# A change to a kernel

A Trainium2 kernel in raw Bass. Each change is traced through the code before it is run; then its result is given, and at the end why.

## The inputs

From the reference program:

~~~python
kernel_name = 'mk_seq_postln_d1_jaxref_r8_7a7bdb'
~~~

The reference program's inputs, by name, type and shape:

~~~text
L0_attn_x: float32 [4, 1024, 128]
L0_attn_time_decay: float32 [128]
L0_attn_time_first: float32 [128]
L0_attn_time_mix_k: float32 [1, 1, 128]
L0_attn_time_mix_v: float32 [1, 1, 128]
L0_attn_time_mix_r: float32 [1, 1, 128]
L0_attn_W_key: float32 [128, 128]
L0_attn_W_value: float32 [128, 128]
L0_attn_W_receptance: float32 [128, 128]
L0_attn_W_output: float32 [128, 128]
L0_ffn_centroids: float32 [8, 128]
L0_ffn_routing_bias: float32 [8]
L0_ffn_Wfc_r: float32 [8, 512, 128]
L0_ffn_Wproj_r: float32 [8, 128, 512]
L0_ffn_Wfc_sh: float32 [2, 512, 128]
L0_ffn_Wproj_sh: float32 [2, 128, 512]
~~~

## The kernel

This version passes the check below. Parts that the changes do not touch are left out, as marked.

~~~python
from contextlib import ExitStack
import numpy as np
import concourse.bass as bass
from concourse import mybir
ALU = mybir.AluOpType
ACT = mybir.ActivationFunctionType
AX_X = mybir.AxisListType.X
F32 = mybir.dt.float32
F16 = mybir.dt.float16
I32 = mybir.dt.int32
U32 = mybir.dt.uint32
P = 128
B, T, C = 4, 1024, 128
TOKENS = B * T
CH = 512
TILES = CH // P
CHUNKS = TOKENS // CH
HALVES = T // CH
NT = TOKENS // P
E = 8
NS = 2
TOP_K = 2
FF = 512
FC = FF // P
SF = NS * FC
UT = 256
UH = UT // P
CAP = TOKENS + UT
ROW = 2 * C + 2
DUMP = E * CAP
UNITS = (TOP_K * TOKENS + E * (UT - 1)) // UT
RING = 4
BODY = 2 * RING
assert (UNITS + 1) % BODY == 0
EXPERT_BITS = E.bit_length() - 1
EPS = 1e-5
NEWTON = 3
SW = 64.0
SX = 64.0
SH = 16.0
K_ID, K_I8, K_EB, K_EN, K_IU, K_END = np.cumsum([0, P, TILES * E, E, E, UNITS]).tolist()
class Chunk:
    def __init__(self, half, par):
        self.half, self.par, self.n = half, par, half * 2 + par
class Unit:
    def __init__(self, g, j):
        self.g, self.j = g, j
        self.n = g * BODY + (j - 1)
        self.buf = (j - 1) % RING
        self.turn = g * (BODY // RING) + (j - 1) // RING
        self.first = isinstance(g, int) and self.n < RING
    def back(self, k):
        return Unit(self.g, self.j - k)
FIRST_UNITS = [Unit(0, j) for j in range(1, BODY)]
LAST_UNIT = Unit((UNITS + 1) // BODY - 1, BODY - 1)
PASSES = (UNITS + 1) // BODY
LAST0, LAST1 = (Chunk(CHUNKS // 2 - 1, i) for i in range(2))
def build(nc, xT, w_att, vecs, w_sh, w_rt, cent, bias, kf, kh, kid, out):
    ctx = ExitStack()
    with ctx:
        def sb(name, shape, dt=F32):
            return ctx.enter_context(nc.sbuf_tensor(name, shape, dt))
        def sem(name):
            return ctx.enter_context(nc.semaphore(name))
        sorted_x = nc.dram_tensor("sorted_x", (DUMP + UT, ROW), F16, kind="Internal").ap()
        routed_y = nc.dram_tensor("routed_y", (TOKENS * TOP_K, C), F32, kind="Internal").ap()
# ... lines 67 to 73 left out
        before = half_consts[:, P:2 * P]
# ... lines 75 to 178 left out
        ps = ctx.enter_context(nc.psum_tensor("ps", [P, 8, 512], F32))
        K, V, R, ATT = (ps[:, i, :] for i in range(4))
        HID = [hid[i // 2][:, i % 2 * CH:(i % 2 + 1) * CH] for i in range(4)]
        TR = ps[:, 4, :].bitcast(F16).rearrange("p (s n) -> p s n", s=2)
        FCB = [ps[:, 5 + i, :] for i in range(2)]
        Y = ps[:, 7, :]
        LOGIT = ps[:, 3, 0:TILES * E]
        RANK = ps[:, 2, 64:64 + TILES * E]
        TOTAL = ps[:, 2, 128:128 + E]
        FCU = [ps[:, 2 * i:2 * i + 2, :].rearrange("p b n -> p (b n)") for i in range(2)]
        TRU = [ps[:, 4 + i, 0:UT].bitcast(F16).rearrange("p (s n) -> p s n", s=2) for i in range(2)]
        YU = [ps[:, 6 + i, 0:UH * C] for i in range(2)]
# ... lines 191 to 290 left out
            def load_chunk(c):
                first = isinstance(c.half, int) and c.half == 0
                if not first:
                    sp.wait_ge(att_ready, c.n - 1)
                src = xT[:, bass.ds(c.half, 1), c.par * CH:c.par * CH + CH + 1]
                sp.dma_start(xt[c.par][:, :], src.rearrange("p a n -> p (a n)")).then_inc(xt_in[c.par], 16)
                if not first:
                    sp.wait_ge(w_low, c.n - 1)
                sp.dma_start(stage[c.par][:, :],
                             w_rt[bass.ds(c.n, 1), :, :].rearrange("a p n -> (a p) n")).then_inc(stage_in[c.par], 16)
# ... lines 301 to 320 left out
            def load_unit(u):
                r = sp.value_load(unit_row[0:1, bass.ds(u.n, 1)], min_val=0, max_val=DUMP)
                if not u.first:
                    sp.wait_ge(u_turned, u.n - RING + 1)
                    sp.wait_ge(u_ids, u.n - RING + 1)
                sp.dma_start(xs[u.buf][:, :, :],
                             sorted_x[bass.ds(r, UT), :].rearrange("(j p) w -> p j w", p=P)).then_inc(xs_in[u.buf], 16)
# ... lines 328 to 350 left out
            def mix_x(c, i, bank, ready):
                nc.tensor.matmul(bank, att_w[:, i, 0, :], xt[c.par][:, 1:CH + 1], start=True, stop=False)
                nc.tensor.matmul(bank, att_w[:, i, 1, :], xt[c.par][:, 0:CH], start=False, stop=True).then_inc(ready, 1)
            def turn(c):
                pe.wait_ge(rows_done, c.n + 1)
                for s in range(2):
                    for t in range(TILES):
                        mm = nc.tensor.transpose(TR[:, s, t * P:(t + 1) * P], rows[c.par][:, t, s * C:(s + 1) * C], ident_h)
                mm.then_inc(turned, 1)
            def route(c):
                pe.wait_ge(x1t_done, c.n + 1)
                for t in range(TILES):
                    for i, (s, w) in enumerate(((0, 0), (0, 1), (1, 0))):
                        mm = nc.tensor.matmul(LOGIT[:, t * E:(t + 1) * E], x1t[c.par][:, s, t * P:(t + 1) * P], cent_w[:, w, :],
                                              start=(t == 0 and i == 0), stop=(i == 2), skip_group_check=True)
                mm.then_inc(logit_ready, 1)
            def rank(c):
                pe.wait_ge(chosen_done, c.n + 1)
                for t in range(TILES):
                    for s in range(t + 1):
                        nc.tensor.matmul(RANK[:, t * E:(t + 1) * E], before if s == t else ones_h, chosen[:, s * E:(s + 1) * E],
                                         start=(t == 0), stop=(s == t), skip_group_check=True)
                for s in range(TILES):
                    mm = nc.tensor.matmul(TOTAL, ones_h, chosen[:, s * E:(s + 1) * E], start=False, stop=(s == TILES - 1),
                                          skip_group_check=True)
                mm.then_inc(rank_ready, 1)
            def shared_fc(c, f):
                n = c.n * SF + f
                if not (isinstance(n, int) and n < 2):
                    pe.wait_ge(hid_done, n - 1)
                for i, (w, s) in enumerate(((0, 0), (0, 1), (1, 0))):
                    mm = nc.tensor.matmul(FCB[f % 2], sh_w[:, w, f * P:(f + 1) * P], x1t[c.par][:, s, :],
                                          start=(i == 0), stop=(i == 2))
                mm.then_inc(fc_ready, 1)
            def shared_proj(c, f):
                if f == 0 and not (isinstance(c.n, int) and c.n == 0):
                    pe.wait_ge(base_done, c.n)
                pe.wait_ge(hid_done, c.n * SF + f + 1)
                for t in range(TILES):
                    mm = nc.tensor.matmul(Y[:, t * C:(t + 1) * C], HID[f % 4][:, t * P:(t + 1) * P], sh_raw[:, 1, f * P:(f + 1) * P],
                                          start=(f == 0 and t == 0), stop=(f == SF - 1), skip_group_check=True)
                mm.then_inc(proj_done, 1)
            def attend_out(c):
                pe.wait_ge(gated_done, c.n + 1)
                for t in range(TILES):
                    o = ATT[:, t * P:(t + 1) * P]
                    nc.tensor.matmul(o, gated[:, t * P:(t + 1) * P], att_raw[:, 3, :], start=(t == 0), stop=False, skip_group_check=True)
                    mm = nc.tensor.matmul(o, xt[c.par][:, 1 + t * P:1 + (t + 1) * P], ident, start=False, stop=True,
                                          skip_group_check=True)
                mm.then_inc(att_ready, 1)
            def step(c, q, n):
                if q is not None:
                    route(q)
                for f in range(SF + 1):
                    if q is not None and f < SF:
                        shared_fc(q, f)
                    if f == 1 and n is not None:
                        mix_k(n)
                    if q is not None:
                        if f == 1 and c is None:
                            rank(q)
                        if f > 0:
                            shared_proj(q, f - 1)
                        if f == 4 and c is not None:
                            rank(q)
                    if f == 5 and c is not None:
                        attend_out(c)
                if n is not None:
                    mix_x(n, 1, V, v_ready)
                if c is not None:
                    turn(c)
                if n is not None:
                    if q is not None:
                        pe.wait_ge(taken_done, q.n + 1)
                    mix_x(n, 2, R, r_ready)
            def mix_k(c):
                pe.wait_ge(xt_in[c.par], c.half * 16 + 16)
                if not (isinstance(c.n, int) and c.n == 0):
                    pe.wait_ge(diff_done, c.n * 2)
                mix_x(c, 0, K, k_ready)
# ... lines 431 to 446 left out
            def unit_turn(u):
                pe.wait_ge(xs_in[u.buf], (u.turn + 1) * 16)
                if not (isinstance(u.n, int) and u.n < 2):
                    pe.wait_ge(u_xt, u.n - 1)
                for s in range(2):
                    for k in range(UH):
                        mm = nc.tensor.transpose(TRU[u.buf % 2][:, s, k * P:(k + 1) * P], xs[u.buf][:, k, s * C:(s + 1) * C], ident_h)
                mm.then_inc(u_turned, 1)
            def experts_of(n):
                words = nc.values_load_multi_w_load_instructions(
                    codes[0:1, bass.ds(n, 1), :].rearrange("p a n -> p (a n)"), engines=[mybir.EngineType.PE],
                    min_val=0, max_val=E ** (RING + 1) - 1)[1]
                return [(words[0] >> (EXPERT_BITS * i)) & (E - 1) for i in range(RING + 1)] + \
                       [(words[1] >> (EXPERT_BITS * i)) & (E - 1) for i in range(1, RING + 1)]
            def expert_weights(e, s, layer):
                return rt_w[:, bass.ds(e, 1), s, layer * FF:(layer + 1) * FF].rearrange("p a n -> p (a n)")
            def unit_fc(u, e):
                b = u.buf % 2
                w = [expert_weights(e, s, 0) for s in range(2)]
                pe.wait_ge(u_xt, u.n + 1)
                for f in range(FC):
                    if f % 2 == 0 and not (isinstance(u.n, int) and u.n < 2):
                        pe.wait_ge(u_hid, u.n * 2 - 3 + f // 2)
                    for i, (a, s) in enumerate(((0, 0), (0, 1), (1, 0))):
                        mm = nc.tensor.matmul(FCU[b][:, f * UT:(f + 1) * UT], w[a][:, f * P:(f + 1) * P], x1t[b][:, s, 0:UT],
                                              start=(f % 2 == 0 and i == 0), stop=(i == 2), skip_group_check=True)
                    if f % 2 == 1:
                        mm.then_inc(u_fc, 1)
            def unit_proj(u, e):
                b = u.buf % 2
                w = [expert_weights(e, s, 1) for s in range(2)]
                if not (isinstance(u.n, int) and u.n < 2):
                    pe.wait_ge(u_ys, u.n - 1)
                for f in range(FC):
                    if f % 2 == 0:
                        pe.wait_ge(u_hidl, u.n * 2 + 1 + f // 2)
                    for k in range(UH):
                        h = [x[b][:, f * UT + k * P:f * UT + (k + 1) * P] for x in (hid_h, hid_l)]
                        for i, (s, a) in enumerate(((0, 0), (0, 1), (1, 0))):
                            mm = nc.tensor.matmul(YU[b][:, k * C:(k + 1) * C], h[s], w[a][:, f * P:(f + 1) * P],
                                                  start=(f == 0 and k == 0 and i == 0), stop=(f == FC - 1 and i == 2),
                                                  skip_group_check=True)
                mm.then_inc(u_y, 1)
            pe.wait_ge(base_done, CHUNKS)
            pe.wait_ge(taken_done, CHUNKS)
            pe.wait_ge(w_low, E)
            pe.wait_ge(table_ready, 1)
            e = experts_of(0)
            unit_turn(FIRST_UNITS[0])
            for n, u in enumerate(FIRST_UNITS[1:], 1):
                unit_turn(u)
                unit_fc(u.back(1), e[n - 1])
                if n > 1:
                    unit_proj(u.back(2), e[n - 2])
            with pe.Fori(1, PASSES) as g:
                e = experts_of(g * BODY - 3)
                for j in range(BODY):
                    u = Unit(g, j)
                    unit_turn(u)
                    unit_fc(u.back(1), e[j + 1])
                    unit_proj(u.back(2), e[j])
            e = experts_of(UNITS - 2)
            unit_fc(LAST_UNIT, e[1])
            unit_proj(LAST_UNIT.back(1), e[0])
            unit_proj(LAST_UNIT, e[1])
        @block.scalar
        def _(act):
            def relus(c):
                act.wait_ge(diff_done, c.n * 2 + 2)
                nc.scalar.activation(relu[:, 0, :, :], diff[:, :, :], ACT.Relu).then_inc(relu_done, 1)
                nc.scalar.activation(relu[:, 1, :, :], diff[:, :, :], ACT.Relu, scale=-1.0).then_inc(relu_done, 1)
            def exps(c):
                act.wait_ge(relu_done, c.n * 2 + 2)
                nc.scalar.activation(expd[:, :, 0, :], relu[:, :, 0, :], ACT.Exp, scale=-1.0).then_inc(exp_state, 1)
                nc.scalar.activation(expd[:, :, 1, :], relu[:, :, 1, :], ACT.Exp, scale=-1.0).then_inc(exp_out, 1)
            def gates(c):
                act.wait_ge(r_ready, c.n + 1)
                nc.scalar.activation(exp_r[:, :], R, ACT.Exp, scale=-1.0).then_inc(gate_done, 1)
            def high_weights(c):
                act.wait_ge(stage_in[c.par], c.half * 16 + 16)
                nc.scalar.activation(rt_w[:, bass.ds(c.n, 1), 0, :].rearrange("p a n -> p (a n)"), stage[c.par][:, :],
                                     ACT.Copy, scale=SW).then_inc(w_high, 1)
            def normalise(c):
                act.wait_ge(norm_done, c.n * 2 + 2)
                for t in range(TILES):
                    nc.scalar.activation(x1[c.par][:, t, :], ATT[:, t * P:(t + 1) * P], ACT.Identity,
                                         bias=shift[:, t:t + 1], scale=rstd[:, t:t + 1]).then_inc(x1_done, 1)
            def copy_turned(c):
                act.wait_ge(turned, c.n + 1)
                nc.scalar.activation(x1t[c.par][:, :, :], TR, ACT.Copy).then_inc(x1t_done, 1)
            def squash(c):
                act.wait_ge(logits_done, c.n * 2 + 2)
                nc.scalar.activation(exps_l[:, :, :], logits[:, :, :], ACT.Exp, scale=-1.0).then_inc(expl_done, 1)
            def shared_gelu(c, f):
                n = c.n * SF + f
                act.wait_ge(fc_ready, n + 1)
                if not (isinstance(n, int) and n < 4):
                    act.wait_ge(proj_done, n - 3)
                nc.scalar.activation(HID[f % 4], FCB[f % 2], ACT.Gelu, scale=1.0 / (SW * SX)).then_inc(hid_done, 1)
            def step(c, q, n):
                if q is not None:
                    squash(q)
                    shared_gelu(q, 0)
                    shared_gelu(q, 1)
                if c is not None:
                    high_weights(c)
                if q is not None:
                    for f in range(2, SF - 1):
                        shared_gelu(q, f)
                if n is not None:
                    relus(n)
                if q is not None:
                    shared_gelu(q, SF - 1)
                if c is not None:
                    normalise(c)
                if n is not None:
                    exps(n)
                if c is not None:
                    copy_turned(c)
                if n is not None:
                    gates(n)
            act.wait_ge(att_in, 32)
            nc.scalar.activation(decay[:, :], vec[:, 0:1], ACT.Exp).then_inc(decay_done, 1)
            relus(Chunk(0, 0))
            exps(Chunk(0, 0))
            gates(Chunk(0, 0))
            step(Chunk(0, 0), None, Chunk(0, 1))
            step(Chunk(0, 1), Chunk(0, 0), Chunk(1, 0))
            with act.Fori(1, CHUNKS // 2 - 1) as h:
                step(Chunk(h, 0), Chunk(h - 1, 1), Chunk(h, 1))
                step(Chunk(h, 1), Chunk(h, 0), Chunk(h + 1, 0))
            step(LAST0, Chunk(CHUNKS // 2 - 2, 1), LAST1)
            step(LAST1, LAST0, None)
            step(None, LAST1, None)
            act.wait_ge(gap_done, CHUNKS)
            nc.scalar.activation(gap_e[:, :], gap[:, :], ACT.Exp, scale=-1.0).then_inc(gapt_done, 1)
            def unit_xt(u):
                act.wait_ge(u_turned, u.n + 1)
                if not (isinstance(u.n, int) and u.n < 2):
                    act.wait_ge(u_fc, u.n * 2 - 2)
                nc.scalar.activation(x1t[u.buf % 2][:, :, 0:UT], TRU[u.buf % 2], ACT.Copy).then_inc(u_xt, 1)
            def unit_gelu(u):
                b = u.buf % 2
                for h in range(2):
                    part = slice(h * 2 * UT, (h + 1) * 2 * UT)
                    act.wait_ge(u_fc, u.n * 2 + 1 + h)
                    if not (isinstance(u.n, int) and u.n < 2):
                        act.wait_ge(u_hidl, u.n * 2 - 3 + h)
                    nc.scalar.activation(hid[b][:, part], FCU[b][:, part], ACT.Gelu, scale=1.0 / (SW * SX)).then_inc(u_hid, 1)
            def unit_y(u):
                act.wait_ge(u_y, u.n + 1)
                if not u.first:
                    act.wait_ge(y_out[u.buf], u.turn * (16 * UH))
                nc.scalar.activation(ys[u.buf][:, :, :], YU[u.buf % 2], ACT.Copy, scale=1.0 / (SW * SH)).then_inc(u_ys, 1)
            act.wait_ge(hid_done, CHUNKS * SF)
            act.wait_ge(proj_done, CHUNKS * SF)
            unit_xt(FIRST_UNITS[0])
            for u in FIRST_UNITS[1:]:
                unit_xt(u)
                unit_gelu(u.back(1))
                if u.n > 1:
                    unit_y(u.back(2))
            with act.Fori(1, PASSES) as g:
                for j in range(BODY):
                    u = Unit(g, j)
                    unit_xt(u)
                    unit_gelu(u.back(1))
                    unit_y(u.back(2))
            unit_gelu(LAST_UNIT)
            unit_y(LAST_UNIT.back(1))
            unit_y(LAST_UNIT)
            def roots(n):
                act.wait_ge(f_var, n + 1)
                nc.scalar.activation(root[:, :], var_e[:, :], ACT.Sqrt).then_inc(f_root, 1)
            def finish(n, i):
                act.wait_ge(f_norm, n * 2 + 2)
                k = n * 2 + i
                if k >= 4:
                    act.wait_ge(stored[k % 4], k // 4 * 16)
                for t in range(TILES):
                    j = i * TILES + t
                    nc.scalar.activation(fin[k % 4][:, t, :], total[n][:, j, :], ACT.Identity,
                                         bias=f_shift[n % 2][:, j:j + 1], scale=f_rstd[n % 2][:, j:j + 1]).then_inc(fin_done, 1)
            roots(0)
            for n in range(CHUNKS // 2):
                finish(n, 0)
                if n < CHUNKS // 2 - 1:
                    roots(n + 1)
                    finish(n, 1)
        @block.vector
        def _(dve):
            v = nc.vector
            def per_tile(x):
                return x.rearrange("p (t e) -> p t e", e=E)
            def scan_max(c):
                S = state[c.par]
                if c.par == 1:
                    dve.wait_ge(q_done, c.n)
                    v.tensor_copy(S[:, :, 0:1], state[0][:, :, CH:CH + 1]).then_inc(carried, 1)
                    dve.wait_ge(carried, c.half + 1)
                dve.wait_ge(k_ready, c.n + 1)
                v.tensor_tensor_scan(S[:, 0, 1:CH + 1], w_row[:, :], K, S[:, 0, 0:1], ALU.add, ALU.max).then_inc(o_done, 1)
                dve.wait_ge(o_done, c.n + 1)
                v.scalar_tensor_tensor(out=diff[:, 0, :], in0=S[:, 0, 0:CH], scalar=neg_w[:, 0:1], in1=K,
                                       op0=ALU.add, op1=ALU.subtract).then_inc(diff_done, 1)
                v.scalar_tensor_tensor(out=diff[:, 1, :], in0=K, scalar=vec[:, 1:2], in1=S[:, 0, 0:CH],
                                       op0=ALU.add, op1=ALU.subtract).then_inc(diff_done, 1)
            def values(c):
                dve.wait_ge(v_ready, c.n + 1)
                dve.wait_ge(exp_state, c.n + 1)
                v.tensor_tensor(b2v[:, :], V, expd[:, 0, 0, :], ALU.mult).then_inc(b2v_done, 1)
                dve.wait_ge(exp_out, c.n + 1)
                v.tensor_tensor(bv[:, :], V, expd[:, 1, 1, :], ALU.mult).then_inc(bv_done, 1)
            def scan_p(c):
                S = state[c.par]
                dve.wait_ge(b2v_done, c.n + 1)
                v.tensor_tensor_scan(S[:, 1, 1:CH + 1], expd[:, 1, 0, :], b2v[:, :], S[:, 1, 0:1], ALU.mult, ALU.add).then_inc(p_done, 1)
            def scan_q(c):
                S = state[c.par]
                v.tensor_tensor_scan(S[:, 2, 1:CH + 1], expd[:, 1, 0, :], expd[:, 0, 0, :], S[:, 2, 0:1], ALU.mult, ALU.add).then_inc(q_done, 1)
            def old_part(c):
                dve.wait_ge(q_done, c.n + 1)
                v.tensor_tensor(aq[:, :], state[c.par][:, 2, 0:CH], expd[:, 0, 1, :], ALU.mult).then_inc(aq_done, 1)
            def denominators(c):
                dve.wait_ge(aq_done, c.n + 1)
                v.tensor_tensor(den[:, :], aq[:, :], expd[:, 1, 1, :], ALU.add).then_inc(den_done, 1)
            def join(c):
                dve.wait_ge(gate_done, c.n + 1)
                dve.wait_ge(den_done, c.n + 1)
                v.scalar_tensor_tensor(out=both[:, :], in0=exp_r[:, :], scalar=1.0, in1=den[:, :],
                                       op0=ALU.add, op1=ALU.mult).then_inc(both_done, 1)
            def reciprocal(c):
                dve.wait_ge(both_done, c.n + 1)
                v.reciprocal(inverse[:, :], both[:, :]).then_inc(inverse_done, 1)
            def gated_out(c):
                dve.wait_ge(num_done, c.n + 1)
                dve.wait_ge(inverse_done, c.n + 1)
                v.tensor_tensor(gated[:, :], num[:, :], inverse[:, :], ALU.mult).then_inc(gated_done, 1)
# ... lines 685 to 689 left out
                v.tensor_tensor(ln_d[:, 0:w], bst[:, 0:w, 1], bst[:, 0:w, 4], ALU.subtract).then_inc(mv_s, 1)
                v.tensor_tensor(ln_s[:, 0:w], bst[:, 0:w, 2], bst[:, 0:w, 5], ALU.add).then_inc(mv_s, 1)
                v.tensor_tensor(ln_m[:, 0:w], bst[:, 0:w, 1], bst[:, 0:w, 4], ALU.add).then_inc(mv_s, 1)
                dve.wait_ge(mv_s, n * 5 + 1)
                v.tensor_tensor(ln_q[:, 0:w], ln_d[:, 0:w], ln_d[:, 0:w], ALU.mult).then_inc(mv_s, 1)
                dve.wait_ge(mv_s, n * 5 + 2)
                v.tensor_scalar(ln_e[:, 0:w], ln_s[:, 0:w], 1.0 / C, eps, ALU.mult, ALU.add).then_inc(mv_s, 1)
                dve.wait_ge(mv_s, n * 5 + 5)
                v.scalar_tensor_tensor(out=var_e[:, 0:w], in0=ln_q[:, 0:w], scalar=0.25, in1=ln_e[:, 0:w],
                                       op0=ALU.mult, op1=ALU.add).then_inc(var_s, 1)
            def rsqrt(c, rs_s, norm_s, between):
                done = [0]
                def link(ins):
                    ins.then_inc(rs_s, 1)
                    if done[0] < len(between):
                        between[done[0]]()
                    done[0] += 1
                    dve.wait_ge(rs_s, c.n * (2 + 3 * NEWTON - 1) + done[0])
                dve.wait_ge(var_done, c.n + 1)
                link(v.tensor_scalar(half_bits[:, 0:TILES], var_e[:, 0:TILES].bitcast(I32), 1, None, ALU.logical_shift_right))
                link(v.tensor_scalar(root[:, 0:TILES].bitcast(I32), half_bits[:, 0:TILES], -1.0, float(0x5f3759df), ALU.mult, ALU.add))
                for i in range(NEWTON):
                    link(v.tensor_tensor(rs_a[:, 0:TILES], root[:, 0:TILES], root[:, 0:TILES], ALU.mult))
                    link(v.scalar_tensor_tensor(out=rs_b[:, 0:TILES], in0=rs_a[:, 0:TILES], scalar=-0.5, in1=var_e[:, 0:TILES],
                                                op0=ALU.mult, op1=ALU.mult))
                    last = v.scalar_tensor_tensor(out=rstd[:, 0:TILES] if i == NEWTON - 1 else root[:, 0:TILES], in0=rs_b[:, 0:TILES], scalar=1.5,
                                                  in1=root[:, 0:TILES], op0=ALU.add, op1=ALU.mult)
                    if i < NEWTON - 1:
                        link(last)
                last.then_inc(norm_s, 1)
                dve.wait_ge(norm_s, c.n * 2 + 1)
                v.scalar_tensor_tensor(out=shift[:, 0:TILES], in0=ln_m[:, 0:TILES], scalar=-0.5, in1=rstd[:, 0:TILES],
                                       op0=ALU.mult, op1=ALU.mult).then_inc(norm_s, 1)
            def norm_stats(c):
                dve.wait_ge(att_ready, c.n + 1)
                stats(c.n, [ATT[:, t * P:(t + 1) * P] for t in range(TILES)], EPS, bst_done, mv_done, var_done)
            def split_rows(c):
                dve.wait_ge(x1_done, c.n * TILES + TILES)
                if not (isinstance(c.half, int) and c.half == 0):
                    dve.wait_ge(scattered[c.par], c.half * (TILES * TOP_K * 16))
                x = x1[c.par][:, :, :]
                v.tensor_scalar(rows[c.par][:, :, 0:C], x, SX, None, ALU.mult).then_inc(high_done, 1)
                dve.wait_ge(high_done, c.n + 1)
                v.scalar_tensor_tensor(out=rows[c.par][:, :, C:2 * C], in0=x, scalar=SX, in1=rows[c.par][:, :, 0:C],
                                       op0=ALU.mult, op1=ALU.subtract).then_inc(rows_done, 1)
            def take_logits(c):
                dve.wait_ge(logit_ready, c.n + 1)
                v.tensor_scalar(logits[:, 0, :], LOGIT, 1.0 / (SW * SX), None, ALU.mult).then_inc(logits_done, 1)
                v.scalar_tensor_tensor(out=logits[:, 1, :], in0=LOGIT, scalar=1.0 / (SW * SX), in1=bias_row[:, :],
                                       op0=ALU.mult, op1=ALU.add).then_inc(logits_done, 1)
            def choose(c):
                dve.wait_ge(expl_done, c.n + 1)
                v.tensor_scalar(exps_1[:, :, :], exps_l[:, :, :], 1.0, None, ALU.add).then_inc(exp1_done, 1)
                dve.wait_ge(exp1_done, c.n + 1)
                v.reciprocal(scores[:, :, :], exps_1[:, :, :]).then_inc(scores_done, 1)
                dve.wait_ge(scores_done, c.n + 1)
            def choose_max(c):
                for t in range(TILES):
                    v.max(top[:, t, :], scores[:, 1, t * E:(t + 1) * E]).then_inc(top_done, 1)
                dve.wait_ge(top_done, c.n * TILES + TILES)
            def choose_index(c):
                for t in range(TILES):
                    v.max_index(top_i[:, t, :], top[:, t, :], scores[:, 1, t * E:(t + 1) * E]).then_inc(topi_done, 1)
            def top_floats(c):
                dve.wait_ge(topi_done, c.n * TILES + TILES)
                v.tensor_copy(top_f[:, :, :].rearrange("p k t -> p t k"), top_i[:, :, 0:TOP_K]).then_inc(topf_done, 1)
            def one_hots(c):
                dve.wait_ge(topf_done, c.n + 1)
                for k in range(TOP_K):
                    v.tensor_tensor(per_tile(hot[:, k, :]), per_tile(iota8),
                                    top_f[:, k, :].unsqueeze(2).to_broadcast([P, TILES, E]), ALU.is_equal).then_inc(hot_done, 1)
            def either(c):
                dve.wait_ge(hot_done, c.n * 2 + 2)
                v.tensor_tensor(chosen[:, :], hot[:, 0, :], hot[:, 1, :], ALU.add).then_inc(chosen_done, 1)
            def gaps(c):
                v.tensor_tensor(hot_s[:, :, :], hot[:, :, :],
                                scores[:, 0:1, :].to_broadcast([P, TOP_K, TILES * E]), ALU.mult).then_inc(hots_done, 1)
                dve.wait_ge(hots_done, c.n + 1)
                v.tensor_reduce(got[:, :, :], hot_s[:, :, :].rearrange("p k (t e) -> p k t e", e=E), AX_X, ALU.add).then_inc(got_done, 1)
                dve.wait_ge(got_done, c.n + 1)
                v.tensor_tensor(gap[:, bass.ds(c.n * TILES, TILES)], got[:, 0, :], got[:, 1, :], ALU.subtract).then_inc(gap_done, 1)
            def slot_steps(c):
                def add_taken():
                    dve.wait_ge(rank_ready, c.n + 1)
                    if not (isinstance(c.n, int) and c.n == 0):
                        dve.wait_ge(taken_done, c.n)
                    v.tensor_tensor(per_tile(slot_e[:, :]), per_tile(RANK), taken[:, :].unsqueeze(1).to_broadcast([P, TILES, E]),
                                    ALU.add).then_inc(slote_done, 1)
                def take():
                    dve.wait_ge(slote_done, c.n + 1)
                    v.tensor_tensor(taken[:, :], TOTAL, taken[:, :], ALU.add).then_inc(taken_done, 1)
                def pick():
                    v.tensor_tensor(hot_r[:, :, :], hot[:, :, :],
                                    slot_e[:, :].unsqueeze(1).to_broadcast([P, TOP_K, TILES * E]), ALU.mult).then_inc(hotr_done, 1)
                def reduce():
                    dve.wait_ge(hotr_done, c.n + 1)
                    v.tensor_reduce(slot_f[:, :, :], hot_r[:, :, :].rearrange("p k (t e) -> p k t e", e=E), AX_X, ALU.add).then_inc(slotf_done, 1)
                def to_int():
                    dve.wait_ge(slotf_done, c.n + 1)
                    v.tensor_copy(slot[c.par][:, :, :], slot_f[:, :, :]).then_inc(slot_done, 1)
                return [add_taken, take, pick, reduce, to_int]
            def low_weights(c):
                high, low = (rt_w[:, bass.ds(c.n, 1), s, :].rearrange("p a n -> p (a n)") for s in range(2))
                dve.wait_ge(w_high, c.n + 1)
                v.scalar_tensor_tensor(out=low, in0=stage[c.par][:, :], scalar=SW, in1=high,
                                       op0=ALU.mult, op1=ALU.subtract).then_inc(w_low, 1)
            def add_shared(c):
                dve.wait_ge(proj_done, c.n * SF + SF)
                v.scalar_tensor_tensor(out=base[:, bass.ds(c.n * TILES, TILES), :], in0=Y.rearrange("p (t d) -> p t d", d=C),
                                       scalar=0.5, in1=x1[c.par][:, :, :],
                                       op0=ALU.mult, op1=ALU.add).then_inc(base_done, 1)
            def step(c, q, n):
                if c is not None:
                    values(c)
                if q is not None:
                    take_logits(q)
                if c is not None:
                    scan_p(c)
                if q is not None:
                    choose(q)
                if c is not None:
                    scan_q(c)
                if q is not None:
                    choose_max(q)
                if c is not None:
                    old_part(c)
                if q is not None:
                    choose_index(q)
                if c is not None:
                    denominators(c)
                if q is not None:
                    top_floats(q)
                if c is not None:
                    join(c)
                if q is not None:
                    one_hots(q)
                    either(q)
                if c is not None:
                    reciprocal(c)
                    gated_out(c)
                if n is not None:
                    scan_max(n)
                steps = slot_steps(q) if q is not None else []
                if c is not None:
                    norm_stats(c)
                    rsqrt(c, rs_step, norm_done, steps)
                else:
                    for s in steps:
                        s()
                if q is not None:
                    gaps(q)
                if c is not None:
                    low_weights(c)
                    split_rows(c)
                if q is not None and c is None:
                    units_table()
                if q is not None:
                    add_shared(q)
            def units_table():
                tab = [0]
                def link(ins):
                    ins.then_inc(table, 1)
                    tab[0] += 1
                    dve.wait_ge(table, tab[0])
                dve.wait_ge(taken_done, CHUNKS)
                v.tensor_copy(end_row[:, :], taken[:, :]).then_inc(ends_ready, 1)
                link(v.tensor_tensor(cnt_f[:, :], taken[:, :], consts[:, K_EN:K_EN + E], ALU.add))
                link(v.tensor_copy(cnt_i[:, :], cnt_f[:, :]))
                link(v.tensor_scalar(tile_i[:, :], cnt_i[:, :], UT.bit_length() - 1, None, ALU.logical_shift_right))
                link(v.tensor_copy(tile_f[:, :], tile_i[:, :]))
                link(v.tensor_tensor_scan(cum[:, :], ones8[:, :], tile_f[:, :], 0.0, ALU.mult, ALU.add))
                cum_b = cum[:, :].unsqueeze(1).to_broadcast([P, UNITS, E])
                link(v.tensor_tensor(past[:, :, :], iota_u.unsqueeze(2).to_broadcast([P, UNITS, E]), cum_b, ALU.is_ge))
                link(v.tensor_reduce(unit_e[:, :], past[:, :, :], AX_X, ALU.add))
                link(v.tensor_tensor(past_c[:, :, :], past[:, :, :], cum_b, ALU.mult))
                link(v.tensor_reduce(unit_s[:, :], past_c[:, :, :], AX_X, ALU.max))
                link(v.tensor_tensor(unit_j[:, :], iota_u, unit_s[:, :], ALU.subtract))
                link(v.tensor_scalar(unit_r[:, :], unit_e[:, :], float(CAP), None, ALU.mult))
                link(v.scalar_tensor_tensor(out=unit_r2[:, :], in0=unit_j[:, :], scalar=float(UT), in1=unit_r[:, :],
                                            op0=ALU.mult, op1=ALU.add))
                link(v.tensor_scalar(unit_row[:, :], unit_r2[:, :], float(DUMP), None, ALU.min))
                link(v.memset(unit_w[:, UNITS:UNITS + 2 * RING], 0.0))
                link(v.tensor_scalar(unit_w[:, 0:UNITS], unit_e[:, :], float(E - 1), None, ALU.min))
                link(v.scalar_tensor_tensor(out=code2[:, :], in0=unit_w[:, 1:UNITS + 2 * RING - 1], scalar=float(E),
                                            in1=unit_w[:, 0:UNITS + 2 * RING - 2], op0=ALU.mult, op1=ALU.add))
                link(v.scalar_tensor_tensor(out=code4[:, :], in0=code2[:, 2:UNITS + RING + 2], scalar=float(E ** 2),
                                            in1=code2[:, 0:UNITS + RING], op0=ALU.mult, op1=ALU.add))
                link(v.scalar_tensor_tensor(out=codes[:, :, 0], in0=unit_w[:, RING:UNITS + RING], scalar=float(E ** RING),
                                            in1=code4[:, 0:UNITS], op0=ALU.mult, op1=ALU.add))
                v.scalar_tensor_tensor(out=codes[:, :, 1], in0=unit_w[:, 2 * RING:UNITS + 2 * RING], scalar=float(E ** RING),
                                       in1=code4[:, RING:UNITS + RING], op0=ALU.mult, op1=ALU.add).then_inc(table_ready, 1)
            count = [0]
            def counted(ins):
                ins.then_inc(prep, 1)
                count[0] += 1
            counted(v.memset(w_row[:, :], 0.0))
            counted(v.memset(state[0][:, 0, 0:1], -1e38))
            counted(v.memset(state[0][:, 1:3, 0:1], 0.0))
            counted(v.memset(ones8[:, :], 1.0))
            dve.wait_ge(att_in, 32)
            counted(v.tensor_scalar(one_minus[:, :], vec[:, 2:5], -1.0, 1.0, ALU.mult, ALU.add))
            dve.wait_ge(prep, count[0])
            for i in range(3):
                counted(v.tensor_scalar(att_w[:, i, 0, :], att_raw[:, i, :], vec[:, 2 + i:3 + i], None, ALU.mult))
                counted(v.tensor_scalar(att_w[:, i, 1, :], att_raw[:, i, :], one_minus[:, i:i + 1], None, ALU.mult))
                if i == 0:
                    assert count[0] == PREP_K
            assert count[0] == PREP_MIX
            dve.wait_ge(decay_done, 1)
            counted(v.tensor_scalar(neg_w[:, :], decay[:, :], -1.0, None, ALU.mult))
            dve.wait_ge(prep, count[0])
            counted(v.tensor_scalar(w_row[:, :], w_row[:, :], neg_w[:, 0:1], None, ALU.add))
            dve.wait_ge(prep, count[0])
            scan_max(Chunk(0, 0))
            dve.wait_ge(consts_in, 48)
            dve.wait_ge(shared_in, 48)
            counted(v.tensor_copy(taken[:, :], consts[:, K_EB:K_EB + E]))
            counted(v.tensor_scalar(cent_w[:, 0, :], cent_raw[:, :], SW, None, ALU.mult))
            counted(v.tensor_scalar(sh_w[:, 0, :], sh_raw[:, 0, :], SW, None, ALU.mult))
            dve.wait_ge(prep, count[0])
            counted(v.scalar_tensor_tensor(out=cent_w[:, 1, :], in0=cent_raw[:, :], scalar=SW, in1=cent_w[:, 0, :],
                                           op0=ALU.mult, op1=ALU.subtract))
            counted(v.scalar_tensor_tensor(out=sh_w[:, 1, :], in0=sh_raw[:, 0, :], scalar=SW, in1=sh_w[:, 0, :],
                                           op0=ALU.mult, op1=ALU.subtract))
            assert count[0] == PREP_ALL, count[0]
            step(Chunk(0, 0), None, Chunk(0, 1))
            step(Chunk(0, 1), Chunk(0, 0), Chunk(1, 0))
            with dve.Fori(1, CHUNKS // 2 - 1) as h:
                step(Chunk(h, 0), Chunk(h - 1, 1), Chunk(h, 1))
                step(Chunk(h, 1), Chunk(h, 0), Chunk(h + 1, 0))
            step(LAST0, Chunk(CHUNKS // 2 - 2, 1), LAST1)
            step(LAST1, LAST0, None)
            step(None, LAST1, None)
            dve.wait_ge(gapt_done, 1)
            v.tensor_scalar(gap_1[:, :], gap_e[:, :], 1.0, None, ALU.add).then_inc(mix_step, 1)
            dve.wait_ge(mix_step, 1)
            v.reciprocal(gap_r[:, :], gap_1[:, :]).then_inc(mix_step, 1)
            dve.wait_ge(mix_step, 2)
            v.tensor_scalar(mix[:, 0, :], gap_r[:, :], 0.5, None, ALU.mult).then_inc(mix_done, 1)
            v.tensor_scalar(mix[:, 1, :], gap_r[:, :], -0.5, 0.5, ALU.mult, ALU.add).then_inc(mix_done, 1)
            def unit_split(u):
                b = u.buf % 2
                for h in range(2):
                    part = slice(h * 2 * UT, (h + 1) * 2 * UT)
                    dve.wait_ge(u_hid, u.n * 2 + 1 + h)
                    if h == 0 and not (isinstance(u.n, int) and u.n < 2):
                        dve.wait_ge(u_y, u.n - 1)
                    v.tensor_scalar(hid_h[b][:, part], hid[b][:, part], SH, None, ALU.mult).then_inc(u_hidh, 1)
                    dve.wait_ge(u_hidh, u.n * 2 + 1 + h)
                    v.scalar_tensor_tensor(out=hid_l[b][:, part], in0=hid[b][:, part], scalar=SH, in1=hid_h[b][:, part],
                                           op0=ALU.mult, op1=ALU.subtract).then_inc(u_hidl, 1)
            for u in FIRST_UNITS:
                unit_split(u)
            with dve.Fori(1, PASSES) as g:
                for j in range(BODY):
                    unit_split(Unit(g, j))
            def combine(n):
                for i in range(2):
                    dve.wait_ge(acc_done, n * 2 + i + 1)
                    for t in range(TILES):
                        k = (n * 2 + i) * TILES + t
                        v.scalar_tensor_tensor(out=total[n][:, i * TILES + t, :], in0=yl[:, k, C:2 * C],
                                               scalar=mix[:, 1, k:k + 1], in1=acc[(n * 2 + i) % 4][:, t, :],
                                               op0=ALU.mult, op1=ALU.add).then_inc(total_done, 1)
            def last_stats(n):
                dve.wait_ge(total_done, (n + 1) * 2 * TILES)
                stats(n, [total[n][:, t, :] for t in range(2 * TILES)], EPS / 4, f_bst, f_mv, f_var)
            def last_norm(n):
                dve.wait_ge(f_root, n + 1)
                v.reciprocal(rs_y[:, :], root[:, :]).then_inc(f_rs, 1)
                dve.wait_ge(f_rs, n * 3 + 1)
                v.scalar_tensor_tensor(out=rs_a[:, :], in0=rs_y[:, :], scalar=-0.5, in1=rs_y[:, :],
                                       op0=ALU.mult, op1=ALU.mult).then_inc(f_rs, 1)
                dve.wait_ge(f_rs, n * 3 + 2)
                v.tensor_tensor(rs_b[:, :], rs_a[:, :], var_e[:, :], ALU.mult).then_inc(f_rs, 1)
                dve.wait_ge(f_rs, n * 3 + 3)
                if n > 1:
                    dve.wait_ge(fin_done, (n - 1) * 2 * TILES)
                v.scalar_tensor_tensor(out=f_rstd[n % 2][:, :], in0=rs_b[:, :], scalar=1.5, in1=rs_y[:, :],
                                       op0=ALU.add, op1=ALU.mult).then_inc(f_norm, 1)
                dve.wait_ge(f_norm, n * 2 + 1)
                v.scalar_tensor_tensor(out=f_shift[n % 2][:, :], in0=ln_m[:, :], scalar=-0.5, in1=f_rstd[n % 2][:, :],
                                       op0=ALU.mult, op1=ALU.mult).then_inc(f_norm, 1)
            dve.wait_ge(mix_done, 2)
            for n in range(CHUNKS // 2):
                combine(n)
                if n > 0:
                    last_norm(n - 1)
                last_stats(n)
            n, k = CHUNKS // 2 - 1, CHUNKS - 1
            last_norm(n)
            dve.wait_ge(f_norm, n * 2 + 2)
            dve.wait_ge(stored[k % 4], 16)
            for t in range(TILES):
                j = TILES + t
                v.tensor_scalar(fin[k % 4][:, t, :], total[n][:, j, :], f_rstd[n % 2][:, j:j + 1], f_shift[n % 2][:, j:j + 1],
                                ALU.mult, ALU.add).then_inc(fin_last, 1)
        @block.gpsimd
        def _(pool):
            g_ = nc.gpsimd
            def hold_wait(i):
                g_.tensor_tensor(waiter[:, i, :], no_ids[:, :], no_ids[:, :], ALU.add)
            def numerator_a(c):
                pool.wait_ge(p_done, c.n + 1)
                pool.wait_ge(exp_out, c.n + 1)
                g_.tensor_tensor(ap_[:, :], expd[:, 0, 1, :], state[c.par][:, 1, 0:CH], ALU.mult).then_inc(ap_done, 1)
            def numerator_b(c):
                pool.wait_ge(ap_done, c.n + 1)
                pool.wait_ge(bv_done, c.n + 1)
                g_.tensor_tensor(num[:, :], ap_[:, :], bv[:, :], ALU.add).then_inc(num_done, 1)
            def result_rows(c, k):
                if k == 0:
                    pool.wait_ge(rows_done, c.n + 1)
                    pool.wait_ge(slot_done, c.n + 1)
                    if not (isinstance(c.half, int) and c.half == 0):
                        pool.wait_ge(scattered[c.par], c.half * (TILES * TOP_K * 16))
                else:
                    pool.wait_ge(scattered[c.par], c.half * (TILES * TOP_K * 16) + TILES * 16)
                g_.tensor_copy(rows[c.par][:, :, 2 * C:ROW].bitcast(I32),
                               row_ids[:, bass.ds(c.n * TILES, TILES), k:k + 1]).then_inc(ids_done, 1)
                pool.wait_ge(ids_done, c.n * 2 + k + 1)
            def scatter(c, k):
                for t in range(TILES):
                    g_.indirect_dma_start(sorted_x, bass.IndirectOffsetOnAxis(ap=slot[c.par][:, k, t:t + 1].bitcast(U32), axis=0),
                                          rows[c.par][:, t, :], None).then_inc(scattered[c.par], 16)
            def step(c, q):
                if c is not None:
                    numerator_a(c)
                    numerator_b(c)
                if q is not None:
                    for k in range(TOP_K):
                        result_rows(q, k)
                        hold_wait(0)
                        scatter(q, k)
            pool.wait_ge(consts_in, 48)
            g_.memset(no_ids[:, :], 0).then_inc(ids_made, 1)
            pool.wait_ge(ids_made, 1)
            g_.memset(pad[:, :, 0:2 * C], 0.0).then_inc(pad_made, 1)
# ... lines 1028 to 1034 left out
            def unit_ids(u):
                pool.wait_ge(xs_in[u.buf], (u.turn + 1) * 16)
                if not u.first:
                    pool.wait_ge(y_out[u.buf], u.turn * (16 * UH))
                g_.tensor_tensor(unit_id[u.buf][:, :], xs[u.buf][:, :, 2 * C:ROW].bitcast(I32).rearrange("p k a -> p (k a)"),
                                 no_ids[:, :], ALU.add).then_inc(u_ids, 1)
            def put_results(u):
                for k in range(UH):
                    g_.indirect_dma_start(routed_y, bass.IndirectOffsetOnAxis(ap=unit_id[u.buf][:, k:k + 1].bitcast(U32), axis=0),
                                          ys[u.buf][:, k, :], None, bounds_check=TOKENS * TOP_K - 1,
                                          oob_is_err=False).then_inc(y_out[u.buf], 16)
            def ids_and_put(u):
                pool.wait_ge(u_ids, u.n)
                pool.wait_ge(u_ys, u.n)
                unit_ids(u)
                put_results(u.back(1))
# ... lines 1051 to 1059 left out
            def first_results(n):
                tiles = slice(n * TILES, (n + 1) * TILES)
                pool.wait_ge(yl_in[n], 16)
                if n >= 2:
                    pool.wait_ge(acc_done, n - 1)
                g_.tensor_tensor(weighted[n % 2][:, :, :], yl[:, tiles, 0:C], mix[:, 0, tiles].unsqueeze(2).to_broadcast([P, TILES, C]),
                                 ALU.mult).then_inc(weighted_done, 1)
                pool.wait_ge(weighted_done, n + 1)
                if n >= 4:
                    pool.wait_ge(total_done, (n - 3) * TILES)
                g_.tensor_tensor(acc[n % 4][:, :, :], weighted[n % 2][:, :, :], base[:, tiles, :], ALU.add).then_inc(acc_done, 1)
# ... lines 1071 to 1073 left out
PREP_K, PREP_MIX, PREP_ALL = 7, 11, 18
def kernel(**inputs):
# ... lines 1076 to 1085 left out
    def layers(fc, proj):
        n = fc.shape[0]
        one = fc.transpose(0, 2, 1)
        two = proj.reshape(n, C, FC, P).transpose(0, 3, 2, 1).reshape(n, P, FF)
        return _np.stack([one, two], axis=2)
# ... lines 1091 to 1096 left out
    kf[:, K_I8:K_I8 + TILES * E] = _np.tile(_np.arange(E), TILES)
# ... lines 1098 to 1105 left out
    for name, arr in dict(xT=xT, w_att=w_att, vecs=vecs, w_sh=w_sh, w_rt=w_rt, cent=cent, bias=bias, kf=kf, kh=kh, kid=kid).items():
        arr = _np.ascontiguousarray(arr)
        arrays[f"in_{name}"] = arr
        args.append(nc.dram_tensor(f"in_{name}", arr.shape, _mybir.dt.from_np(arr.dtype), kind="ExternalInput").ap())
    args.append(nc.dram_tensor("out_0", (B, T, C), _mybir.dt.float32, kind="ExternalOutput").ap())
# ... lines 1111 to 1114 left out
~~~

## The check

Each version is built for the chip and then run in the instruction-level simulator with its race detector on. The run must end, and the outputs must be finite and agree with the reference within bounds. A version can fail by a data race, a semaphore race, a deadlock, NaN or inf, wrong values, a read of memory that it has not written, or a refusal by the build. The simulator fills memory that was never written with NaN and refuses most reads of bytes that still belong to an earlier tile.

## Change 1, to the kernel above

~~~diff
--- before.py
+++ after.py
@@ -557,11 +557,10 @@
                     relus(n)
                 if q is not None:
                     shared_gelu(q, SF - 1)
-                if c is not None:
-                    normalise(c)
                 if n is not None:
                     exps(n)
                 if c is not None:
+                    normalise(c)
                     copy_turned(c)
                 if n is not None:
                     gates(n)
@@ -799,34 +798,27 @@
                                        scalar=0.5, in1=x1[c.par][:, :, :],
                                        op0=ALU.mult, op1=ALU.add).then_inc(base_done, 1)
             def step(c, q, n):
-                if c is not None:
-                    values(c)
                 if q is not None:
                     take_logits(q)
                 if c is not None:
-                    scan_p(c)
+                    old_part(c)
                 if q is not None:
                     choose(q)
                 if c is not None:
-                    scan_q(c)
+                    denominators(c)
                 if q is not None:
                     choose_max(q)
                 if c is not None:
-                    old_part(c)
+                    join(c)
                 if q is not None:
                     choose_index(q)
-                if c is not None:
-                    denominators(c)
-                if q is not None:
                     top_floats(q)
                 if c is not None:
-                    join(c)
+                    reciprocal(c)
+                    gated_out(c)
                 if q is not None:
                     one_hots(q)
                     either(q)
-                if c is not None:
-                    reciprocal(c)
-                    gated_out(c)
                 if n is not None:
                     scan_max(n)
                 steps = slot_steps(q) if q is not None else []
@@ -840,7 +832,13 @@
                     gaps(q)
                 if c is not None:
                     low_weights(c)
+                if n is not None:
+                    values(n)
+                if c is not None:
                     split_rows(c)
+                if n is not None:
+                    scan_p(n)
+                    scan_q(n)
                 if q is not None and c is None:
                     units_table()
                 if q is not None:
@@ -912,6 +910,9 @@
             counted(v.scalar_tensor_tensor(out=sh_w[:, 1, :], in0=sh_raw[:, 0, :], scalar=SW, in1=sh_w[:, 0, :],
                                            op0=ALU.mult, op1=ALU.subtract))
             assert count[0] == PREP_ALL, count[0]
+            values(Chunk(0, 0))
+            scan_p(Chunk(0, 0))
+            scan_q(Chunk(0, 0))
             step(Chunk(0, 0), None, Chunk(0, 1))
             step(Chunk(0, 1), Chunk(0, 0), Chunk(1, 0))
             with dve.Fori(1, CHUNKS // 2 - 1) as h:
~~~

### Trace

1. The diff, hunk by hunk.
 - Scalar `step`: `exps(n)` (relu to expd, `exp_state`/`exp_out`) moves ahead of `normalise(c)` (bank 3 to x1, `x1_done`).
 - Vector `step`, front: `values(c)`, `scan_p(c)`, `scan_q(c)` leave. The other stages of c are paired differently with those of q, and `one_hots(q)`, `either(q)` now follow `gated_out(c)`.
 - Vector `step`, tail: `values(n)` (bank 1, expd, b2v, bv) goes between `low_weights(c)` and `split_rows(c)`. `scan_p(n)`, `scan_q(n)` (state rows 1 and 2) follow `split_rows(c)`.
 - Vector prologue: all three for `Chunk(0, 0)`.

2. Scalar: can `exps(n)` overwrite expd while c still needs it? It waits `relu_done >= n.n*2+2`, and `relus(n)` waits `diff_done >= n.n*2+2`, from `scan_max(n)`. Before that, vector has passed `q_done` (in `old_part(c)`), `aq_done` (in `denominators(c)`) and `den_done` (in `join(c)`). The gpsimd read of `expd[:, 0, 1, :]` ends with `ap_done`, then `num_done`, which `gated_out(c)` waits for. `scan_p(c)` is covered because `numerator_a` waits `p_done`; the b2v read is covered by `b2v_done`, the bv read by `bv_done` under `num_done`. All readers are finished before diff(n).

3. Are relu and diff safe? `scan_max(n)` rewrites diff after vector met `exp_state` and `exp_out` for c in the earlier `values(c)`, and these follow `relu_done` for c. `relus(n)` rewrites relu only after that diff, so `exps(c)` has finished reading. For n = 1 the prologue `values(0)` gives the waits; for n = 4 the preceding tail does; for n = 7 likewise. The change preserves the order.

4. Count the moved work. Prologue: chunk 0. `step(0,None,1)`: n = 1. `step(1,0,2)`: n = 2. Loop h = 1, 2: n = 3, 4, 5, 6. `step(LAST0,5,LAST1)`: n = 7. The two last steps have n None. That is 8 of each, in order, so `b2v_done`, `p_done`, `q_done` end at 8. At `scan_max(1)` the wait is `q_done >= 1`, met by the prologue; at `scan_max(7)` it is 7, after `scan_q(6)`. `old_part(7)` waits 8, met at the tail before.

5. Can `values(n)` deadlock between low weights and rows? It waits `v_ready >= n.n+1`. Tensor issues `mix_x(n, 1, V, v_ready)` before `turn(c)`, the stage that needs `rows_done(c)`; V therefore does not depend on `split_rows(c)`. R(n) does come after `turn(c)`, but only `gates(n)` and the next `join` need it. V needs the f loop finished: `attend_out(c)` needs `gated_done(c)`, already issued, and `shared_proj(q, 7)` needs scalar's last gelu. That sits after `relus(n)`, whose diff was issued earlier on vector. `mix_k(n)` at f == 1 waits `diff_done >= n.n*2`, from c. There is no ring here.

6. Does scalar close a ring? `exps(n)` waits only for relus. Then `normalise(c)` waits `norm_done >= c.n*2+2`, and vector emits that in `rsqrt(c)` before `values(n)`. `copy_turned(c)` needs rows, which need `x1_done`, issued by then. In `step(0,None,1)` the same line runs with no q. It ends.

7. Delayed `either(q)`: tensor reaches `rank(q)` at f == 4, before `attend_out(c)` at f == 5. `either(q)` now needs `num_done(c)`, from gpsimd. The gpsimd `step` writes numerators of c before rows of q, so it needs no slot of q first; `slot_done(q)` is after `rank(q)`. The numerators want `p_done(c)`, `exp_out(c)` and `bv_done(c)`, all earlier than before. The gate wait in `join(c)` needs R(c), which needed `rows_done(q)` and `taken_done(q-1)`, from the previous vector step. For c = 1, q = 0 both exist or are not required. The gpsimd driver loop is left out; its `step` body is printed.

8. PSUM banks. Bank 2: `rank(q)` writes while `gates(c)` could read R? `either(q)` is after `join(c)`, which waited `gate_done(c)`. Closed. Then `mix_x(n, 2, R)` waits `taken_done`, and `take` waits `slote_done`, so both vector readers are finished. Bank 1: the next write, V(n+1), follows `attend_out(n)`, which waits `gated_done(n)`; that follows `bv_done(n)` through `num_done`, and b2v through p. While vector reads bank 1, tensor's next writes are to bank 4, then 2; scalar reads bank 3. Bank 3: `take_logits(q)` finishes before `expl_done(q)`'s first half and second half via `logits_done >= 2(q.n+1)`; `choose(q)` still precedes `gated_out(c)`, hence attend_out. `route(c)` follows `x1t_done(c)`, after `x1_done(c)`. No conflict.

9. b2v, bv, num and gated rewrites. `values(n)` overwrites bv after `num_done(c)` was waited for, and b2v after `p_done(c)` by the same chain. gpsimd overwrites num for n only after `bv_done(n)`; vector had waited `att_ready(c)` in `norm_stats(c)`, and tensor had waited `gated_done(c)`, so the old num and inverse were consumed. `gated` itself is protected by the same `att_ready`.

10. State. n = 2 writes `state[0][:, 1:3, 1:]` at the end of `step(1,0,2)`. Its readers were the carry copy in `scan_max(1)`, closed by `carried >= 1`; `old_part(0)`, closed by `aq_done`; and gpsimd for 0, closed by `num_done`. Column 0 stays the memset zero. For n = 1 column 0 of state[1] is copied and waited for before `scan_p(1)`. Its source row 1 at CH was complete: `num_done(0)` implies `p_done`. RAW on expd is met by `exp_state`/`exp_out`, and on b2v by `b2v_done`. The Trainium skill says the VectorE drain does not make a same-engine read-after-write safe; these explicit waits are the cover.

11. Router stages packed closer: `choose_index(q)` then `top_floats(q)` meets `topi_done >= (q.n+1)*TILES`; `one_hots` waits `topf_done`; `either` waits `hot_done`. `aq`, `den`, `both`, `inverse` each keep their own wait, and the next overwrite follows a waited consumer. `chosen` for q overwrites after `rank_ready(q-1)` was waited for in `add_taken`. `low_weights(c)` keeps its `w_high` wait. rstd and shift rewrites still follow the `x1_done` wait in `split_rows`.

12. Prologue `values(0)` occupies the position it already had, first after `PREP_ALL`; the tensor opening is left out, but its need for `v_ready(0)` is the same. No buffers, operands or access patterns are new. The bodies of `stats` are partly left out, and it keeps its place. Forecast: a software-pipelining shift that holds. The riskiest new access is `exps(n)` overwriting expd earlier, closed by `dve.wait_ge(num_done, c.n + 1)` ahead of `scan_max(n)`. No fault is found.

Verdict before the run: it passes the check (chance of passing: 93 in 100).

### Result

The version passed the check.

## Why change 1 passed

A near version deadlocked:

~~~text
DeadlockException: Deadlock detected!
simulate(): machine quiescent with 53 timeline(s) still parked — deadlock:
  core 0 I-3813: parked on SemWait { wait: SyncWait { sync_type: semaphore, id: 121, ant_name: Some("diff_done"), wait_mode: sem_ge_imm, wait_value: Some(4), wait_reg: None }, receive_overhead_ns: 8 }
  core 0 I-4550: parked on SemWait { wait: SyncWait { sync_type: semaphore, id: 131, ant_name: Some("both_done"), wait_mode: sem_ge_imm, wait_value: Some(1), wait_reg: None }, receive_overhead_ns: 7 }
[cut]
~~~

From that version to this one:

~~~diff
--- before.py
+++ after.py
@@ -810,11 +810,10 @@
                     choose_max(q)
                 if c is not None:
-                    reciprocal(c)
+                    join(c)
                 if q is not None:
                     choose_index(q)
                     top_floats(q)
                 if c is not None:
-                    join(c)
-                if c is not None:
+                    reciprocal(c)
                     gated_out(c)
                 if q is not None:
~~~

The easiest place to break was the regrouped vector `step`, where each stage of c waits for the stage before it on the same queue. `join(c)` produces `both_done`; `reciprocal(c)` waits `dve.wait_ge(both_done, c.n + 1)`. This version calls `join(c)` after `choose_max(q)`, and `reciprocal(c)` later.

The near version called `reciprocal(c)` first. For chunk 0 the vector queue then waits `both_done` >= 1 while the only increment lies behind that wait. This matches I-4550. I-3813, parked on `diff_done` >= 4, is likely scalar's `relus(Chunk(0, 1))`, whose wait is 1*2+2 = 4; `scan_max(Chunk(0, 1))` stands behind the stuck vector wait. The rule comes from the code: a wait on an in-order queue cannot be met by a later instruction of that queue.

The other risk is the earlier `exps(n)` overwriting `expd`. `relus(n)` needs the new `diff`, which vector issues only after the `aq_done` and `den_done` waits and `dve.wait_ge(num_done, c.n + 1)`, so the old readers have finished. The early `values(n)` closes no ring, because tensor issues `mix_x(n, 1, V, v_ready)` before `turn(c)`, the part that needs `rows_done`. A chip run is not run.

The trace in hindsight. The forecast was right. 

Steps 2, 5 and 6 decided it: they show that the early `exps(n)` destroys nothing still read and that neither moved group waits on its own successor. Step 11 says `both` and `inverse` keep their waits, but does not spell out that `join(c)` must precede `reciprocal(c)`, the order the near version broke.

The pass agrees with the parts that touched left-out lines: the gpsimd driver in step 7, and the tensor opening and `stats` in step 12. It shows no simulator fault there, without showing those lines.

To carry over. When stages of a software-pipelined step are regrouped on one in-order queue, check for every wait that its increment is issued earlier on that queue or by an engine that does not depend on passing it, starting with chunk 0.
